# A change to a kernel

A Trainium2 kernel in Tile for eight cores. Each change is traced through the code before it is run; then its result is given, and at the end why.

## The inputs

From the reference program:

~~~python
kernel_name = 'mk_conv_seq_d2_conv_nchw512_54bc01'
~~~

The reference program's inputs, by name, type and shape, before any split over the cores:

~~~text
x: bfloat16 [8, 512, 32, 32]
L0_conv_norm_w: bfloat16 [512]
L0_conv_norm_b: bfloat16 [512]
L0_conv_qkv_w: bfloat16 [1536, 512]
L0_conv_qkv_b: bfloat16 [1536]
L0_conv_proj_w: bfloat16 [512, 512]
L0_conv_proj_b: bfloat16 [512]
L1_conv_norm_w: bfloat16 [512]
L1_conv_norm_b: bfloat16 [512]
L1_conv_proj_w: bfloat16 [1536, 512]
L1_conv_proj_b: bfloat16 [1536]
L1_conv_out_w: bfloat16 [512, 512]
L1_conv_out_b: bfloat16 [512]
~~~

## The kernel

This version passes the check below.

~~~python
import concourse.bass as bass
from concourse import mybir
from concourse.libnrt import (
    PhysicalAddress,
    get_dma_mask_from_physical,
    logical_to_physical_core_id,
)
from concourse.kernels import custom_comms
from concourse.masks import make_identity
BF = mybir.dt.bfloat16
F32 = mybir.dt.float32
ALU = mybir.AluOpType
ACTF = mybir.ActivationFunctionType
ET = mybir.EngineType
NK = 4
T = 1024
EPS = 1e-5
RZ_LO, RZ_HI = 1e-30, 1e25
CHUNKS = [[(0, 512), (512, 512)], [(0, 512), (512, 256), (768, 256)]]
ORDER = [
    [(0, 0), (1, 0), (0, 1), (1, 1), (0, 2), (0, 3), (1, 2), (1, 3)],
    [(0, 0), (1, 0), (0, 1), (1, 1), (0, 2), (0, 3), (1, 2), (1, 3), (2, 0), (2, 1), (2, 2), (2, 3)],
]
NAMES = [
    ("L0_conv_norm_w", "L0_conv_norm_b", "L0_conv_qkv_w", "L0_conv_qkv_b", "L0_conv_proj_w", "L0_conv_proj_b"),
    ("L1_conv_norm_w", "L1_conv_norm_b", "L1_conv_proj_w", "L1_conv_proj_b", "L1_conv_out_w", "L1_conv_out_b"),
]
def input_shard_spec():
    return {"x": (("core_a", "core_b", "hbm"), None, None, None)}
class Item:
    def __init__(self, fn, cost, earliest, deadline):
        self.fn, self.cost, self.earliest, self.deadline = fn, cost, earliest, deadline
class LayerWeights:
    pass
def kernel(tc, ins, outs):
    nc = tc.nc
    out = outs[0]
    with (
        tc.sbuf_pool(name="const", bufs=1) as const,
        tc.sbuf_pool(name="work", bufs=1) as work,
        tc.sbuf_pool(name="pp", bufs=20) as pp,
        tc.psum_pool(name="ps_s", bufs=3) as ps_s,
        tc.psum_pool(name="ps_m", bufs=2) as ps_m,
    ):
        ident = const.tile([128, 128], BF, name="ident")
        grp = const.tile([128, 128], F32, name="grp")
        grp2 = const.tile([128, 128], F32, name="grp2")
        recv = [const.tile([128, 7, NK, ln], BF, name=f"recv{c}") for c, (_, ln) in enumerate(CHUNKS[1])]
        xin = const.tile([128, NK, T], BF, name="xin", tag="xy")
        x1 = const.tile([128, NK, T], BF, name="x1")
        rz = const.tile([128, 2, 64], F32, name="rz")
        good = const.tile([128, 16], F32, name="good")
        goods = const.tile([128, 8, 16], F32, name="goods")
        ones = const.tile([128, 1], F32, name="ones")
        smraw = const.tile([48, 128], BF, name="smraw")
        smf = const.tile([128, 48], F32, name="smf")
        smb = const.tile([128, 48], BF, name="smb")
        qT = const.tile([128, 4, T], BF, name="qT")
        kT = const.tile([128, 4, T], BF, name="kT")
        vv = const.tile([128, 8, 8, 65], BF, name="v")
        xn = const.tile([128, NK, T], BF, name="xn")
        aT = const.tile([128, 4, T], BF, name="aT")
        xv = ins["x"][0].rearrange("(k p) h w -> p k (h w)", p=128)
        for k in (3, 0, 1, 2):
            nc.sync.dma_start(out=xin[:, k, :], in_=xv[:, k, :])
        def load_small(L, eng):
            nw, nb, _, qb, _, pb = (ins[n] for n in NAMES[L])
            r = 24 * L
            eng.dma_start(out=smraw[r:r + 4, :], in_=nw.rearrange("(k q) -> k q", q=128))
            eng.dma_start(out=smraw[r + 4:r + 8, :], in_=nb.rearrange("(k q) -> k q", q=128))
            eng.dma_start(out=smraw[r + 8:r + 12, :], in_=pb.rearrange("(k q) -> k q", q=128))
            bv = qb.rearrange("(p h j d) -> j p h d", p=4, h=2, j=3, d=64)
            for j in range(3):
                eng.dma_start(out=smraw[r + 12 + 4 * j:r + 16 + 4 * j, :].rearrange("p (h d) -> p h d", h=2),
                              in_=bv[j])
        def load_weights(L, eng):
            w = LayerWeights()
            qw, pw = ins[NAMES[L][2]], ins[NAMES[L][4]]
            w.raw = const.tile([128, 12, 512], BF, name=f"wraw{L}", tag="wraw")
            w.praw = const.tile([128, 4, 512], BF, name=f"praw{L}", tag="praw")
            w.wT = const.tile([128, NK, 3, 512], BF, name=f"wT{L}")
            w.pT = const.tile([128, NK, 512], BF, name=f"pT{L}")
            w.pb = const.tile([128, 4], F32, name=f"pbe{L}")
            w.s0 = 24 * L
            qv = qw.rearrange("(p h j d) c -> h d j p c", p=4, h=2, j=3, d=64)
            rv = w.raw[:].rearrange("q (j p) c -> q j p c", p=4)
            for p in range(4):
                for h in range(2):
                    eng.dma_start(out=rv[h * 64:(h + 1) * 64, :, p, :], in_=qv[h, :, :, p, :])
            eng.dma_start(out=w.praw[:], in_=pw.rearrange("(o q) c -> q o c", q=128))
            return w
        load_small(0, nc.gpsimd)
        W = [load_weights(0, nc.sync)]
        nc.scalar.preload_act_table_set("natural_log_exp_and_others")
        make_identity(nc, ident[:])
        nc.gpsimd.memset(grp[:], 1.0 / 16.0)
        g3 = grp[:].rearrange("p (g e) -> p g e", e=16)
        nc.gpsimd.affine_select(out=g3, in_=g3, compare_op=ALU.is_ge, fill=0.0, base=0,
                                pattern=[[-16, 8], [0, 16]], channel_multiplier=1)
        nc.gpsimd.affine_select(out=g3, in_=g3, compare_op=ALU.is_ge, fill=0.0, base=15,
                                pattern=[[16, 8], [0, 16]], channel_multiplier=-1)
        nc.gpsimd.memset(good[:], 0.0)
        nc.gpsimd.memset(ones[:], 1.0)
        nc.gpsimd.memset(vv[:, :, :, 64:65], 1.0)
        load_small(1, nc.gpsimd)
        nc.gpsimd.tensor_scalar(out=grp2[:], in0=grp[:], scalar1=1.0 / T, scalar2=None, op0=ALU.mult)
        state = {"wide": True, "n": 0}
        def stage(shape, dt):
            if state["wide"]:
                state["n"] += 1
                if state["n"] % 5 < 3:
                    return ps_s.tile(shape, dt, name="stg", tag="s", padded_shape=None)
            return ps_m.tile(shape, dt, name="stg", tag="m")
        def wt_item(L, kind, idx, ev):
            w = W[L]
            pt = stage([128, 4, 128], BF)
            for k in range(4):
                if kind == "w":
                    j, p = idx
                    src = w.raw[:, j * 4 + p, k * 128:(k + 1) * 128]
                else:
                    src = w.praw[:, idx, k * 128:(k + 1) * 128]
                nc.tensor.transpose(pt[:, k, :], src, ident[:])
            if kind == "w":
                dst = w.wT[:, :, j, p * 128:(p + 1) * 128]
            else:
                dst = w.pT[:, :, idx * 128:(idx + 1) * 128]
            if ev == "act" and state["wide"]:
                nc.scalar.copy(dst, pt[:])
            else:
                nc.vector.tensor_copy(dst, pt[:])
        def small_item(L):
            r = 24 * L
            pt = stage([128, 48], BF)
            if L == 0:
                nc.tensor.transpose(pt[:, 0:24], smraw[0:24, :], ident[0:24, 0:24])
            else:
                nc.tensor.transpose(pt[:], smraw[:], ident[0:48, 0:48])
            nc.scalar.copy(smf[:, r:r + 24], pt[:, r:r + 24])
            nc.scalar.copy(smb[:, r:r + 24], pt[:, r:r + 24])
        def pb_item(L):
            w = W[L]
            pt = stage([128, 4], F32)
            for o in range(4):
                for k in range(4):
                    c = w.s0 + 20 + k
                    nc.tensor.matmul(pt[:, o:o + 1], w.pT[:, k, o * 128:(o + 1) * 128], smb[:, c:c + 1],
                                     start=(k == 0), stop=(k == 3))
            nc.vector.tensor_add(w.pb[:], pt[:], smf[:, w.s0 + 8:w.s0 + 12])
        scbi = {}
        def gn_apply(L, pt, src):
            w = W[L]
            msq = work.tile([128, NK], F32, name=f"msq{L}")
            var = work.tile([128, NK], F32, name=f"var{L}")
            nm = work.tile([128, NK], F32, name=f"nm{L}")
            nc.scalar.activation(out=msq[:], in_=pt[:, 0, :], func=ACTF.Square)
            nc.vector.tensor_scalar(out=nm[:], in0=pt[:, 0, :], scalar1=-1.0, scalar2=None, op0=ALU.mult)
            nc.vector.scalar_tensor_tensor(out=var[:], in0=pt[:, 1, :], scalar=EPS, in1=msq[:], op0=ALU.add,
                                           op1=ALU.subtract)
            nc.vector.tensor_scalar(out=var[:], in0=var[:], scalar1=EPS, scalar2=None, op0=ALU.max)
            rstd = work.tile([128, NK], F32, name=f"rstd{L}")
            nc.scalar.activation(out=rstd[:], in_=var[:], func=ACTF.Ln)
            nc.scalar.activation(out=rstd[:], in_=rstd[:], func=ACTF.Exp, scale=-0.5)
            sc = work.tile([128, NK], F32, name=f"sc{L}")
            bi = work.tile([128, NK], F32, name=f"bi{L}")
            nc.vector.tensor_mul(sc[:], rstd[:], smf[:, w.s0:w.s0 + 4])
            for k in range(NK):
                nc.vector.scalar_tensor_tensor(out=bi[:, k:k + 1], in0=sc[:, k:k + 1], scalar=nm[:, k:k + 1],
                                               in1=smf[:, w.s0 + 4 + k:w.s0 + 5 + k], op0=ALU.mult, op1=ALU.add)
            scbi[L] = (sc, bi)
            gn_write(L, src)
        def gn_write(L, src):
            sc, bi = scbi[L]
            for c in range(2):
                for k in range(NK):
                    sl = slice(c * 512, (c + 1) * 512)
                    if k == 3:
                        nc.scalar.activation(out=xn[:, k, sl], in_=src[:, k, sl], func=ACTF.Identity,
                                             scale=sc[:, k:k + 1], bias=bi[:, k:k + 1])
                    else:
                        nc.vector.tensor_scalar(out=xn[:, k, sl], in0=src[:, k, sl], scalar1=sc[:, k:k + 1],
                                                scalar2=bi[:, k:k + 1], op0=ALU.mult, op1=ALU.add)
        def k_item(L, j, p, t0, ln):
            w = W[L]
            dst = qT if j == 0 else kT
            pt = stage([128, ln], F32)
            for k in range(NK):
                nc.tensor.matmul(pt[:], w.wT[:, k, j, p * 128:(p + 1) * 128], xn[:, k, t0:t0 + ln],
                                 start=(k == 0), stop=(k == NK - 1))
            col = w.s0 + 12 + 4 * j + p
            nc.vector.tensor_scalar(out=dst[:, p, t0:t0 + ln], in0=pt[:], scalar1=smf[:, col:col + 1], scalar2=None,
                                    op0=ALU.add)
        def v_item(L, p, half):
            w = W[L]
            pt = stage([128, 4, 128], F32)
            for s in range(4):
                st = half * 4 + s
                for k in range(NK):
                    nc.tensor.matmul(pt[:, s, :], xn[:, k, st * 128:(st + 1) * 128],
                                     w.wT[:, k, 2, p * 128:(p + 1) * 128], start=(k == 0), stop=(k == NK - 1))
            nc.vector.tensor_copy(
                vv[:, half * 4:(half + 1) * 4, 2 * p:2 * p + 2, 0:64],
                pt[:].rearrange("q s (h d) -> q s h d", d=64))
        def run_layer(L, emit_out, extra, tail_fill):
            w = W[L]
            chunks = CHUNKS[L]
            P = {}
            A = {}
            units = []
            for (c, p) in ORDER[L]:
                ni = 512 // chunks[c][1]
                for i0 in range(0, 8, ni):
                    units.append((c, p, i0, ni))
            batches = [units[b:b + 3] for b in range(0, len(units), 3)]
            NB = len(batches)
            first = {}
            mid = {}
            last = {}
            for b, us in enumerate(batches):
                for (c, p, i0, ni) in us:
                    first.setdefault((c, p), b)
                    if i0 + ni > 4:
                        mid.setdefault((c, p), b)
                    last[(c, p)] = b
            def qk_unit(u):
                c, p, i0, ni = u
                t0, ln = chunks[c]
                s = ps_s.tile([128, 2, ni, ln], F32, name="s", tag="s")
                for ii in range(ni):
                    i = i0 + ii
                    for h in range(2):
                        nc.tensor.matmul(s[:, h, ii, :], kT[h * 64:(h + 1) * 64, p, i * 128:(i + 1) * 128],
                                         qT[h * 64:(h + 1) * 64, p, t0:t0 + ln], start=True, stop=True)
                pr = pp.tile([128, 2, ni, ln], BF, name="pr", tag="pr")
                nc.scalar.activation(out=pr[:], in_=s[:], func=ACTF.Exp, scale=0.125)
                for ii in range(ni):
                    P[(c, p, i0 + ii)] = pr[:, :, ii, :]
            def av_finish(c, p, h, pt):
                t0, ln = chunks[c]
                nj = ln // 128
                if (c, p) not in A:
                    A[(c, p)] = pp.tile([128, nj, 128], BF, name="a", tag="a", bufs=3)
                a = A[(c, p)]
                col = (2 * p + h) * 8 + t0 // 128
                r = rz[:, L, col:col + nj]
                nc.vector.reciprocal(r, pt[:, :, 64])
                nc.vector.tensor_tensor(out=a[:, :, h * 64:(h + 1) * 64], in0=pt[:, :, 0:64],
                                        in1=r.unsqueeze(2).broadcast_to([128, nj, 64]), op=ALU.mult)
            def av_item(c, p, h):
                nj = chunks[c][1] // 128
                pt = ps_m.tile([128, nj, 65], F32, name="avp", tag="m")
                for j in range(nj):
                    for i in range(8):
                        nc.tensor.matmul(pt[:, j, :], P[(c, p, i)][:, h, j * 128:(j + 1) * 128],
                                         vv[:, i, 2 * p + h, :], start=(i == 0), stop=(i == 7))
                av_finish(c, p, h, pt)
            def av_last(c, p):
                t0, ln = chunks[c]
                nj = ln // 128
                ni = 512 // ln
                pts = [ps_m.tile([128, nj, 65], F32, name="avp", tag="m") for _ in range(2)]
                for part in (range(0, 8 - ni), range(8 - ni, 8)):
                    for h in range(2):
                        for i in part:
                            for j in range(nj):
                                nc.tensor.matmul(pts[h][:, j, :], P[(c, p, i)][:, h, j * 128:(j + 1) * 128],
                                                 vv[:, i, 2 * p + h, :], start=(i == 0 and j == 0),
                                                 stop=(i == 7 and j == nj - 1))
                for h in range(2):
                    av_finish(c, p, h, pts[h])
            def t_item(c, p):
                t0, ln = chunks[c]
                nj = ln // 128
                a = A[(c, p)]
                pt = stage([128, nj, 128], BF)
                for j in range(nj):
                    nc.tensor.transpose(pt[:, j, :], a[:, j, :], ident[:])
                nc.vector.tensor_copy(aT[:, p, t0:t0 + ln], pt[:].rearrange("q j t -> q (j t)"))
            def proj_item(c, o):
                t0, ln = chunks[c]
                pt = stage([128, ln], F32)
                for k in range(4):
                    nc.tensor.matmul(pt[:], w.pT[:, k, o * 128:(o + 1) * 128], aT[:, k, t0:t0 + ln],
                                     start=(k == 0), stop=(k == 3))
                emit_out(c, o, pt)
            items = []
            add = lambda fn, cost, e, d: items.append(Item(fn, cost, e, d))
            for p in range(4):
                add(lambda p=p: k_item(L, 1, p, 0, 512), 1.06, -1, first[(0, p)] - 1)
                add(lambda p=p: k_item(L, 1, p, 512, 512), 1.06, -1, mid[(0, p)] - 1)
                for c, (t0, ln) in enumerate(chunks):
                    add(lambda p=p, t0=t0, ln=ln: k_item(L, 0, p, t0, ln), 1.06 * ln / 512, -1, first[(c, p)] - 1)
                for hf in range(2):
                    add(lambda p=p, hf=hf: v_item(L, p, hf), 1.09, -1, last[(0, p)])
            done_t = {}
            lastg = ORDER[L][-1]
            for (c, p) in ORDER[L]:
                if (c, p) == lastg:
                    continue
                f = chunks[c][1] / 512
                e = last[(c, p)] + 1
                for h in range(2):
                    add(lambda c=c, p=p, h=h: av_item(c, p, h), 1.15 * f, e, e)
                add(lambda c=c, p=p: t_item(c, p), 0.27 * f, e + 1, e + 1)
                done_t[c] = max(done_t.get(c, 0), e + 1)
            for c in range(len(chunks) - 1):
                for o in range(4):
                    f = chunks[c][1] / 512
                    add(lambda c=c, o=o: proj_item(c, o), 1.06 * f, done_t[c], done_t[c] + 1)
            for fn, cost, e, d in extra:
                add(fn, cost, max(0, NB + e if e < 0 else e), NB + d if d < 0 else d)
            items.sort(key=lambda it: it.deadline)
            state["wide"] = True
            for it in [it for it in items if it.deadline < 0]:
                it.fn()
                items.remove(it)
            state["wide"] = False
            for b, us in enumerate(batches):
                for u in us:
                    qk_unit(u)
                acc = 0.0
                pace = 0.0
                for it in items:
                    if it.deadline >= NB:
                        break
                    acc += it.cost
                    pace = max(pace, acc / max(1, it.deadline - b + 1))
                done = 0.0
                for it in list(items):
                    if it.earliest > b:
                        continue
                    if it.deadline > b and done + it.cost * 0.5 > pace:
                        break
                    it.fn()
                    items.remove(it)
                    done += it.cost
            for it in list(items):
                it.fn()
            av_last(*lastg)
            state["wide"] = True
            tail_fill(3)
            t_item(*lastg)
            tail_fill(2)
            for o in range(4):
                proj_item(lastg[0], o)
        def count_good(L):
            t = work.tile([128, 64], F32, name="inwin")
            nc.vector.tensor_scalar(out=t[:], in0=rz[:, L, :], scalar1=RZ_LO, scalar2=None, op0=ALU.is_ge)
            nc.vector.scalar_tensor_tensor(out=t[:], in0=rz[:, L, :], scalar=RZ_HI, in1=t[:], op0=ALU.is_le,
                                           op1=ALU.mult, accum_out=good[:, L:L + 1])
        def slow_path():
            state["wide"] = True
            xr = W[1].raw[:, 0:8, :].rearrange("q (k c) t -> q k (c t)", c=2)
            for k in range(NK):
                nc.sync.dma_start(out=xr[:, k, :], in_=xv[:, k, :])
            g2 = [work.tile([128, 2, NK], F32, name=f"g2_{c}") for c in range(2)]
            junk3 = pp.tile([128, 1024], BF, name="pr", tag="pr")
            for L in range(2):
                w = W[L]
                src = xr if L == 0 else x1
                if L == 0:
                    gn_write(0, src)
                else:
                    pt = stage([128, 2, NK], F32)
                    for c in range(2):
                        nc.tensor.matmul(pt[:], grp2[:], g2[c][:], start=(c == 0), stop=(c == 1))
                    gn_apply(1, pt, src)
                for p in range(4):
                    for c in range(2):
                        k_item(L, 0, p, c * 512, 512)
                        k_item(L, 1, p, c * 512, 512)
                        v_item(L, p, c)
                for p in range(4):
                    for i in range(8):
                        a = pp.tile([128, 1, 128], BF, name="a", tag="a", bufs=3)
                        for h in range(2):
                            hs = slice(h * 64, (h + 1) * 64)
                            s = ps_s.tile([128, 1024], F32, name="s", tag="s")
                            for c in range(2):
                                nc.tensor.matmul(s[:, c * 512:(c + 1) * 512], qT[hs, p, i * 128:(i + 1) * 128],
                                                 kT[hs, p, c * 512:(c + 1) * 512], start=True, stop=True)
                            mx = work.tile([128, 1], F32, name="mx", tag="mx", bufs=2)
                            nc.vector.reduce_max(out=mx[:], in_=s[:], axis=mybir.AxisListType.X)
                            nc.vector.tensor_scalar(out=mx[:], in0=mx[:], scalar1=-0.125, scalar2=None, op0=ALU.mult)
                            pr = pp.tile([128, 1024], BF, name="pr", tag="pr")
                            nc.scalar.activation(out=pr[:], in_=s[:], func=ACTF.Exp, scale=0.125, bias=mx[:])
                            tp = ps_m.tile([128, 8, 128], BF, name="stg", tag="m")
                            for j in range(8):
                                nc.tensor.transpose(tp[:, j, :], pr[:, j * 128:(j + 1) * 128], ident[:])
                            prt = pp.tile([128, 8, 128], BF, name="pr", tag="pr")
                            nc.vector.tensor_copy(prt[:], tp[:])
                            av = ps_m.tile([128, 1, 65], F32, name="avp", tag="m")
                            for j in range(8):
                                nc.tensor.matmul(av[:, 0, :], prt[:, j, :], vv[:, j, 2 * p + h, :], start=(j == 0),
                                                 stop=(j == 7))
                            r = work.tile([128, 1], F32, name="rzs", tag="rzs", bufs=2)
                            nc.vector.reciprocal(r[:], av[:, :, 64])
                            nc.vector.tensor_scalar(out=a[:, 0, hs], in0=av[:, 0, 0:64], scalar1=r[:], scalar2=None,
                                                    op0=ALU.mult)
                        tp = stage([128, 1, 128], BF)
                        nc.tensor.transpose(tp[:, 0, :], a[:, 0, :], ident[:])
                        nc.vector.tensor_copy(aT[:, p, i * 128:(i + 1) * 128], tp[:, 0, :])
                for c in range(2):
                    sl = slice(c * 512, (c + 1) * 512)
                    for o in range(4):
                        pt = stage([128, 512], F32)
                        for k in range(4):
                            nc.tensor.matmul(pt[:], w.pT[:, k, o * 128:(o + 1) * 128], aT[:, k, sl], start=(k == 0),
                                             stop=(k == 3))
                        if L == 0:
                            nc.vector.scalar_tensor_tensor(out=x1[:, o, sl], in0=pt[:], scalar=w.pb[:, o:o + 1],
                                                           in1=xr[:, o, sl], op0=ALU.add, op1=ALU.add,
                                                           accum_out=g2[c][:, 0, o:o + 1])
                            nc.scalar.activation(out=junk3[:, 0:512], in_=x1[:, o, sl], func=ACTF.Square,
                                                 accum_out=g2[c][:, 1, o:o + 1])
                        else:
                            nc.vector.scalar_tensor_tensor(out=x1[:, o, sl], in0=pt[:], scalar=w.pb[:, o:o + 1],
                                                           in1=x1[:, o, sl], op0=ALU.add, op1=ALU.add)
            ymine = nc.dram_tensor("slow_mine", [512, T], BF)
            yall = nc.dram_tensor("slow_all", [8 * 512, T], BF)
            nc.sync.dma_start(out=ymine[:, :].rearrange("(o q) t -> q o t", q=128), in_=x1[:])
            custom_comms.collective(tc, "AllGather", ALU.bypass, [list(range(8))], [ymine[:, :]], [yall[:, :]])
            nc.sync.dma_start(out=out[:, :, :, :].rearrange("b c h w -> (b c) (h w)"), in_=yall[:, :])
        with tc.manual_schedule(engines={ET.PE}):
            s0 = work.tile([128, 2, NK], F32, name="s0")
            junk = aT[:, 0, :]
            nc.scalar.activation(out=junk, in_=xin[:, 3, :], func=ACTF.Identity, scale=1.0 / T,
                                 accum_out=s0[:, 0, 3:4])
            nc.scalar.activation(out=junk, in_=xin[:, 3, :], func=ACTF.Square, scale=1.0 / 32.0,
                                 accum_out=s0[:, 1, 3:4])
            st = work.tile([128, 3, 2, 6], F32, name="st")
            mv = work.tile([128, 3, 2], F32, name="mv")
            for k in range(3):
                for c in range(2):
                    nc.vector.bn_stats(out=st[:, k, c, :], in_=xin[:, k, c * 512:(c + 1) * 512])
                nc.vector.bn_aggr(out=mv[:, k, :], in_=st[:, k, :, :])
            nc.vector.tensor_mul(s0[:, 1, 0:3], mv[:, :, 0], mv[:, :, 0])
            nc.vector.tensor_add(s0[:, 1, 0:3], s0[:, 1, 0:3], mv[:, :, 1])
            nc.vector.tensor_copy(s0[:, 0, 0:3], mv[:, :, 0])
            for j in (1, 0, 2):
                wt_item(0, "w", (j, 0), "act")
            pt = stage([128, 2, NK], F32)
            nc.tensor.matmul(pt[:], grp[:], s0[:], start=True, stop=True)
            small_item(0)
            gn_apply(0, pt, xin)
            for p in (1, 2):
                for j, ev in ((1, "act"), (0, "dve"), (2, "act")):
                    wt_item(0, "w", (j, p), ev)
            g1 = [work.tile([128, 2, NK], F32, name=f"g1_{c}") for c in range(2)]
            junk2 = recv[0][:, 0, 0, :]
            def out0(c, o, pt):
                t0, ln = CHUNKS[0][c]
                nc.vector.scalar_tensor_tensor(out=x1[:, o, t0:t0 + ln], in0=pt[:], scalar=W[0].pb[:, o:o + 1],
                                               in1=xin[:, o, t0:t0 + ln], op0=ALU.add, op1=ALU.add,
                                               accum_out=g1[c][:, 0, o:o + 1])
                nc.scalar.activation(out=junk2[:, 0:ln], in_=x1[:, o, t0:t0 + ln], func=ACTF.Square,
                                     accum_out=g1[c][:, 1, o:o + 1])
            extra0 = []
            for j in (1, 0, 2):
                extra0.append((lambda j=j: wt_item(0, "w", (j, 3), "act"), 0.27, 0, 5))
            for o in range(4):
                extra0.append((lambda o=o: wt_item(0, "p", o, "act"), 0.27, 0, 8))
            extra0.append((lambda: pb_item(0), 0.4, 9, 10))
            def start_w1():
                W.append(load_weights(1, nc.sync))
                small_item(1)
            extra0.append((start_w1, 0.1, 11, 11))
            for n, j in enumerate((1, 0, 2)):
                extra0.append((lambda j=j: wt_item(1, "w", (j, 0), "act"), 0.27, 16, 17 + n))
            w1 = [("w", (j, p)) for p in range(1, 4) for j in (1, 0, 2)] + [("p", o) for o in range(4)]
            def fill0(n):
                for _ in range(min(n, len(w1))):
                    kind, idx = w1.pop(0)
                    wt_item(1, kind, idx, "act")
            run_layer(0, out0, extra0, fill0)
            fill0(2)
            pt = stage([128, 2, NK], F32)
            for c in range(2):
                nc.tensor.matmul(pt[:], grp2[:], g1[c][:], start=(c == 0), stop=(c == 1))
            gn_apply(1, pt, x1)
            fill0(3)
            count_good(0)
            extra1 = []
            for n, (kind, idx) in enumerate(w1):
                d = 10 if kind == "p" else 3
                extra1.append((lambda kind=kind, idx=idx: wt_item(1, kind, idx, "act"), 0.27, 0, d))
            extra1.append((lambda: pb_item(1), 0.4, 11, 12))
            y = const.tile([128, NK * T], BF, name="y", tag="xy")
            ych = [y[:, NK * t0:NK * (t0 + ln)].rearrange("q (o t) -> q o t", o=NK) for t0, ln in CHUNKS[1]]
            def send(cc, c, sems):
                t0, ln = CHUNKS[1][c]
                for arm in tc.SwitchCoreId([ET.Pool, ET.SP], n=128):
                    rank = arm.logical % 8
                    base = arm.logical - rank
                    phys = [logical_to_physical_core_id(base + r, arm.node_id_4, trn_type="TRN2")
                            for r in range(8)]
                    if rank == 0:
                        if c == 0:
                            cc.wait_entry_barrier(synchronizes=[r[:] for r in recv])
                        ov = [out[r].rearrange("(o q) h w -> q o (h w)", q=128)[:, :, t0:t0 + ln] for r in range(8)]
                        nc.sync.dma_start(out=ov[0], in_=ych[c])
                        for r in range(1, 8):
                            n = bin(get_dma_mask_from_physical(phys[r], phys[0])).count("1")
                            cc.wait_inc(sems[r - 1], n, acquire=[recv[c][:, r - 1]])
                            nc.sync.dma_start(out=ov[r], in_=recv[c][:, r - 1])
                    else:
                        pa = PhysicalAddress.from_phys(phys[0], node_id=arm.node_id_4)
                        cc.remote_dma(recv[c][:, rank - 1], ych[c], remote_sem=sems[rank - 1], pid=pa.pnc,
                                      routing_id=pa.rid,
                                      dma_engine_mask=get_dma_mask_from_physical(phys[rank], phys[0]))
            cnt = [0, 0, 0]
            with tc.collective(replica_groups=[list(range(8))], shared_outs=[r[:] for r in recv] + [goods[:]],
                               sems=22) as cc:
                def out1(c, o, pt):
                    t0, ln = CHUNKS[1][c]
                    nc.vector.scalar_tensor_tensor(out=ych[c][:, o, :], in0=pt[:], scalar=W[1].pb[:, o:o + 1],
                                                   in1=x1[:, o, t0:t0 + ln], op0=ALU.add, op1=ALU.add)
                    cnt[c] += 1
                    if cnt[c] == 4:
                        send(cc, c, cc.sems[7 * c:7 * c + 7])
                run_layer(1, out1, extra1, lambda n: None)
                count_good(1)
                inc = cc.remote_dma_broadcast_einops(goods[:], good[:], remote_sem=cc.sems[21],
                                                     repeat="R p f -> S p R f")
                cc.wait_inc(cc.sems[21], inc, acquire=[goods[:]])
            total = work.tile([128, 1], F32, name="total")
            nc.vector.reduce_sum(out=total[:], in_=goods[:, :, 0:2], axis=mybir.AxisListType.XY)
            pt = stage([128, 1], F32)
            nc.tensor.matmul(pt[0:1, :], total[:], ones[:], start=True, stop=True)
            bad = work.tile([1, 1], mybir.dt.int32, name="bad")
            nc.vector.tensor_scalar(out=bad[:], in0=pt[0:1, :], scalar1=float(8 * 128 * 128), scalar2=None,
                                    op0=ALU.not_equal)
        flag = nc.values_load(bad[0:1, 0:1], min_val=0, max_val=1)
        with tc.If(flag != 0):
            slow_path()
~~~

## The check

Each version is built for the chip and then run in the instruction-level simulator with its race detector on. The run must end, and the outputs must be finite and agree with the reference within bounds. A version can fail by a data race, a semaphore race, a deadlock, NaN or inf, wrong values, a read of memory that it has not written, or a refusal by the build. The simulator fills memory that was never written with NaN and refuses most reads of bytes that still belong to an earlier tile. Tile gives a tile its slot at its first write; tiles of one tag take their slots in the order in which the code first writes them, while other ready work may be reordered; a deadlock over slots is found when the kernel is built.

## Change 1, to the kernel above

~~~diff
--- before.py
+++ after.py
@@ -15,7 +15,8 @@
 NK = 4
 T = 1024
 EPS = 1e-5
-RZ_LO, RZ_HI = 1e-30, 1e25
+RZ_LO, RZ_HI = 1e-30, 1e29
+SHIFT = -40.0
 CHUNKS = [[(0, 512), (512, 512)], [(0, 512), (512, 256), (768, 256)]]
 ORDER = [
     [(0, 0), (1, 0), (0, 1), (1, 1), (0, 2), (0, 3), (1, 2), (1, 3)],
@@ -51,6 +52,7 @@
         rz = const.tile([128, 2, 64], F32, name="rz")
         good = const.tile([128, 16], F32, name="good")
         goods = const.tile([128, 8, 16], F32, name="goods")
+        shift = const.tile([128, 1], F32, name="shift")
         ones = const.tile([128, 1], F32, name="ones")
         smraw = const.tile([48, 128], BF, name="smraw")
         smf = const.tile([128, 48], F32, name="smf")
@@ -99,6 +101,7 @@
                                 pattern=[[-16, 8], [0, 16]], channel_multiplier=1)
         nc.gpsimd.affine_select(out=g3, in_=g3, compare_op=ALU.is_ge, fill=0.0, base=15,
                                 pattern=[[16, 8], [0, 16]], channel_multiplier=-1)
+        nc.gpsimd.memset(shift[:], SHIFT)
         nc.gpsimd.memset(good[:], 0.0)
         nc.gpsimd.memset(ones[:], 1.0)
         nc.gpsimd.memset(vv[:, :, :, 64:65], 1.0)
@@ -232,7 +235,7 @@
                         nc.tensor.matmul(s[:, h, ii, :], kT[h * 64:(h + 1) * 64, p, i * 128:(i + 1) * 128],
                                          qT[h * 64:(h + 1) * 64, p, t0:t0 + ln], start=True, stop=True)
                 pr = pp.tile([128, 2, ni, ln], BF, name="pr", tag="pr")
-                nc.scalar.activation(out=pr[:], in_=s[:], func=ACTF.Exp, scale=0.125)
+                nc.scalar.activation(out=pr[:], in_=s[:], func=ACTF.Exp, scale=0.125, bias=shift[:])
                 for ii in range(ni):
                     P[(c, p, i0 + ii)] = pr[:, :, ii, :]
             def av_finish(c, p, h, pt):
~~~

### Trace

1. The hunks in order.
 - Constants: `RZ_HI` goes from 1e25 to 1e29, and `SHIFT = -40.0` is new.
 - `const` gains a tile `shift`, [128, 1] F32, bufs=1, with its own name.
 - Pool queue: `nc.gpsimd.memset(shift[:], SHIFT)` stands between the second `affine_select` and `memset(good[:], 0.0)`.
 - `qk_unit`: the Exp gains `bias=shift[:]`. Tags "s" and "pr", shapes and semaphores do not change.

2. Is the bias operand legal? An ACTIVATE computes func(scale*in + bias). The Trainium skill's ScalarE page allows a per-partition [128,1] pointer operand there. `shift` is F32 in SBUF on 128 partitions, and `s` and `pr` also cover 128 partitions. `s` is [128, 2, 1, 512] or [128, 2, 2, 256] F32, 4096 bytes over two banks, as before. The operand is legal.

3. Who writes `shift` before the first read? Only the memset writes it, over the whole tile, once, during setup. The first reader is unit (0,0,0) in `run_layer(0, ...)`, traced later, so Tile records a read-after-write from Pool to ACT and emits the semaphore. `with tc.manual_schedule(engines={ET.PE})` names PE only and removes no data dependency. No later write or second tile shares the name. Neither unwritten bytes nor a race follows.

4. Can the new wait close a cycle? The memset needs nothing from PE or ACT. Its Pool neighbours are the `affine_select` on `grp` and the memset of `good`, neither of which waits on attention work. ACT therefore waits on something that always completes. The tags "s", "pr" and "m" keep their first-write order.

5. Does the tile fit? Bytes per partition, small tiles rounded to 32.
 - `const`: `ident`, `grp`, `grp2` 1280; `recv` 28672+14336+14336 = 57344; `xin`/`y` and `x1` 16384; `rz`, `good`, `goods`, `ones` 1120; `smraw`, `smf`, `smb` 544; `qT`, `kT`, `xn`, `aT` 32768; `vv` 8320; raw weights 16384; `wT` 24576; `pT` 8192; `pbe` 64. Sum 166976.
 - `pp`: 20*2048 + 3*1024 = 44032, giving 211008.
 - `work`: twelve GroupNorm tiles 384, `s0` 32, `st` 160, `mv` 32, `g1` 64, `inwin` 256, `g2` 64, `mx` 64, `rzs` 64, `total` 32, `bad` 32, together 1184. That gives 212192.
 - `shift` adds 32: 212224 against about 212,800. There are about 600 bytes left on the printed tiles; allocations inside helpers are not printed.

6. Does exp(x-40) lose anything in `pr`? For a score x near 0, P is e^-40 = 4.2e-18. bf16 has fp32's exponent range, so this is a normal number with the same relative rounding as before. The fp32 affine near -40 rounds by about 2e-6, negligible beside bf16. Across 1024 keys the PSUM sum is about 4e-15 in fp32, far above underflow.

7. Does the factor cancel? `vv[..., 64:65]` is 1.0, so column 64 of `avp` holds the sum of the same shifted P that weights columns 0 to 63. `av_finish` takes `reciprocal(r, pt[:, :, 64])`, about 2.35e17/1024 = 2.3e14, and multiplies the numerators by it. Since e^-40 is in both, `a` is unchanged. First batch, middle and `av_last` all read `pr` tiles from the one changed Exp, so no unit mixes shifted with unshifted weights.

8. Does the window still separate safe rows? With `rz` near 2.3e14, `is_ge 1e-30` and `is_le 1e29` both give 1. Each layer counts 64 entries per partition; two columns over 128 partitions and 8 cores give 131072 = 8*128*128, so `bad` is 0.
 - Upper edge: a sum of at least 1e-29 over 1024 terms has a largest P of at least 1e-32. Terms below 1e-38 lost there matter by at most 1e-6 each, about 1e-3 even in total against that bound.
 - Lower edge: sums up to 1e30 are finite, with numerators of the same order.
 The accepted row maxima run from about -27 to 109, a range that contains ordinary scores.

9. Does `slow_path` need the shift? It subtracts its own row maximum through `bias=mx[:]` and never uses `rz` or `shift`. It stays self-consistent if taken.

10. Weighing: no fault was found. The riskiest new access is the ACT read of `shift[:]` in every `qk_unit`, closed by `nc.gpsimd.memset(shift[:], SHIFT)` earlier in the trace. The remaining doubts are the thin SBUF margin and the undrawn input scale. The forecast is that the version passes.

Verdict before the run: it passes the check (chance of passing: 94 in 100).

### Result

The version passed the check.

## Why change 1 passed

A near version produced NaN or inf:

~~~text
concourse.bass_interp.WorkerFailure: Worker process crashed during simulation: 1 (exit code 1), 2 (exit code 1), 3 (exit code 1), 4 (exit code 1), 5 (exit code 1), 6 (exit code 1), 7 (exit code 1), 8 (exit code 1)
Worker 1 raised bass_rust.NonfiniteError: dt.float32@s_289_set:[[1024, 128], [1, 1024]]_acted has 39181 nonfinite elements, 29.892730712890625%
(The other workers' errors are in this exception's `raised`, and on stderr.)
~~~

From that version to this one:

~~~diff
--- before.py
+++ after.py
@@ -16,5 +16,6 @@
 T = 1024
 EPS = 1e-5
-RZ_LO, RZ_HI = 1e-30, 1e25
+RZ_LO, RZ_HI = 1e-30, 1e29
+SHIFT = -40.0
 CHUNKS = [[(0, 512), (512, 512)], [(0, 512), (512, 256), (768, 256)]]
 ORDER = [
@@ -52,4 +53,5 @@
         good = const.tile([128, 16], F32, name="good")
         goods = const.tile([128, 8, 16], F32, name="goods")
+        shift = const.tile([128, 1], F32, name="shift")
         ones = const.tile([128, 1], F32, name="ones")
         smraw = const.tile([48, 128], BF, name="smraw")
@@ -100,4 +102,5 @@
         nc.gpsimd.affine_select(out=g3, in_=g3, compare_op=ALU.is_ge, fill=0.0, base=15,
                                 pattern=[[16, 8], [0, 16]], channel_multiplier=-1)
+        nc.gpsimd.memset(shift[:], SHIFT)
         nc.gpsimd.memset(good[:], 0.0)
         nc.gpsimd.memset(ones[:], 1.0)
@@ -233,5 +236,5 @@
                                          qT[h * 64:(h + 1) * 64, p, t0:t0 + ln], start=True, stop=True)
                 pr = pp.tile([128, 2, ni, ln], BF, name="pr", tag="pr")
-                nc.scalar.activation(out=pr[:], in_=s[:], func=ACTF.Exp, scale=3.0)
+                nc.scalar.activation(out=pr[:], in_=s[:], func=ACTF.Exp, scale=0.125, bias=shift[:])
                 for ii in range(ni):
                     P[(c, p, i0 + ii)] = pr[:, :, ii, :]
~~~

The place where it could most easily have broken is the unmaxed Exp in `qk_unit`: nothing subtracts a row maximum there, so the exponent itself must stay in fp32 range. The near version had `scale=3.0` and no bias. The message reports 39181 nonfinite elements of 128 x 1024 = 131072 (29.89 %) in the activated value of a tile named `s`. Only two activations read such a tile: this Exp, and the one in `slow_path`, whose `bias=mx[:]` keeps its argument at or below about 0, so the overflow is in this Exp. That Exp overflows once 3.0 times the raw score exceeds about 88.7, a raw score of about 29.6.

This version has `scale=0.125, bias=shift[:]`. The Trainium skill states that an ACTIVATE forms func(scale * in + bias), so a raw score of 29.6 gives 3.7 - 40 = -36.3, and overflow needs 0.125 times the score above about 128.7. At `scale=0.125` the simulator met no nonfinite value. The kernel above also passes with `scale=0.125` and no bias, so the scale alone removes this fault; the shift only moves the bound.

The other risk is underflow or a changed result. e^-40 multiplies both columns 0 to 63 and the ones column 64 of `avp`, and `av_finish` divides one by the other, so it cancels. `memset(shift[:], SHIFT)` fills the operand, and Tile orders that write before the Exp. `RZ_HI` at 1e29 admits the larger reciprocals; at zero scores they are about 2.3e14.

On a chip. No chip run of this version is shown, and a pass in the simulator leaves that open.

The trace in hindsight. The forecast was right. Steps 6 and 7 decided it: for scaled scores above about -47 the shifted values are normal numbers, and the factor cancels.

Step 8 has one false figure, "row maxima run from about -27 to 109". A sum of 1e-29 has logarithm -66.8; adding 40 gives -26.8 for a single dominant term, but with 1024 equal terms the maximum is about -33.7. Accepted maxima can therefore start near -33.7; the conclusion stands.

The overflow bound of the Exp itself was covered only through the window's lower edge. The pass settles the doubts about SBUF space and, for the inputs drawn, the input scale. Whether `slow_path` gives right values is not settled by this result. Step 5 could not count helper allocations, which are not printed.

To carry over. When a softmax Exp without row maximum gets a new scale or constant bias, compute the exponent's range at both ends of fp32 and check that numerator and denominator share the same factor.
